# Decoder layer: rotary self-attention, cross-attention and a 4-bit lookup-table linear layer

A Trainium2 kernel in raw Bass, and a series of changes to it. Each change is traced through the code, then its result is given.

The kernel runs a decoder layer in stages that pass activations through DRAM scratch tensors, with one hand-written instruction stream per engine and semaphores as the only order between them. Stage 2 walks 8 batches of 24 sub-steps, three per key-value unit: PE computes scores, the vector engine takes maxima and reciprocals, the scalar engine exponentiates, the Pool engine scales, and PE transposes the result and multiplies it by the values into `OBANK`. `out_unit` copies each finished unit from `OBANK` to `att`, and `att_high` and `att_low` split pairs of units into high and low float32r parts. PE projects those parts with `w_o` one batch later in `WBANK`, spread over the sub-steps, and `add_part` adds the residual and gathers statistics. Each engine trails `scores` by fixed lags, so a wait is safe only if the awaited work does not stand behind it on its own or another engine's queue.

## The inputs

The reference program's inputs, by name, type and shape:

~~~text
x: float32 [8, 256, 1024]
ctx_4096: float32 [8, 256, 1024]
L0_attn_w_qkv: float32 [1024, 1536]
L0_attn_w_o: float32 [1024, 1024]
L0_xattn_Wq: float32 [1024, 1024]
L0_xattn_bq: float32 [1024]
L0_xattn_Wk: float32 [1024, 1024]
L0_xattn_bk: float32 [1024]
L0_ffn_qweight: int32 [8, 1024, 32]
L0_ffn_lut4: float32 [1024, 16]
L0_ffn_lut8: float32 [1024, 256]
L0_ffn_bias: float32 [1024]
~~~

## The kernel

This version passes the check below. Parts that the changes do not touch are left out, as marked.

~~~python
import math
from contextlib import ExitStack
import numpy as np
import concourse.bass as bass
from concourse import mybir
F32, F32R, I32 = mybir.dt.float32, mybir.dt.float32r, mybir.dt.int32
ALU, ACT, AX = mybir.AluOpType, mybir.ActivationFunctionType, mybir.AxisListType
P = 128
BATCH, SEQ, D = 8, 256, 1024
TOK = BATCH * SEQ
TILES = TOK // P
KT = D // P
HEADS, KVH, HD = 32, 8, 32
REP = HEADS // KVH
KCOLS = KVH * HD
QKV = HEADS * HD + 2 * KCOLS
ROPE = HEADS * HD + KCOLS
RB = ROPE // P
BANK = 512
SLOTS = 4
EPS = 1e-5
MASKED = -1e30
BITS, LEVELS = 4, 16
GROUP = 512
GT = GROUP // P
GROUPS = TOK // GROUP
PICKS = 15
ACC_USES = KT + 1 + 2 * GT
CROSS_SCALE = 1.0 / math.sqrt(D)
# ... lines 30 to 35 left out
def decoder_layer(nc, x, ctx_in, w_qkv, w_o, wq, bq, wk, bk, qweight, lut4, bias, rope, out):
    qk_scr = nc.dram_tensor("qk_scr", (2, ROPE, TOK), F32, kind="Internal").ap()
    v_scr = nc.dram_tensor("v_scr", (TOK, KCOLS), F32, kind="Internal").ap()
    x1_scr = nc.dram_tensor("x1_scr", (TOK, D), F32, kind="Internal").ap()
    x2_scr = nc.dram_tensor("x2_scr", (TOK, D), F32, kind="Internal").ap()
    f_scr = nc.dram_tensor("f_scr", (2, D, D), F32, kind="Internal").ap()
# ... lines 42 to 44 left out
    with top:
        def area():
            stack = ExitStack()
            def sb(name, shape, dt=F32):
                return stack.enter_context(nc.sbuf_tensor(name, shape, dt))
            return stack, sb
        def parts(stack, name, shape):
            hi = stack.enter_context(nc.sbuf_tensor(f"{name}_hi", shape, F32R))
            with nc.sbuf_tensor(f"{name}_in", shape, F32) as whole:
                pass
            return hi, stack.enter_context(nc.sbuf_tensor(f"{name}_lo", shape, F32R)), whole
        def sem(name):
            return top.enter_context(nc.semaphore(name))
        def sems(name, n):
            return [sem(f"{name}{i}") for i in range(n)]
        bank = [top.enter_context(nc.psum_tensor(f"bank{i}", [P, BANK], F32)) for i in range(8)]
        def const(name, shape, dt=F32):
            return top.enter_context(nc.sbuf_tensor(name, shape, dt))
# ... lines 63 to 115 left out
        for name, shape in (("pad_wq", [P, 2, KT, D]), ("pad_ctx", [P, GT, D])):
            a3_wk.enter_context(nc.sbuf_tensor(name, shape, F32))
# ... lines 118 to 133 left out
        x2T_hi, x2T_lo = sb("x2T_hi", [P, 2, KT, P], F32R), sb("x2T_lo", [P, 2, KT, P], F32R)
        y3 = sb("y3", [P, 2, D])
        bias_bc = sb("bias_bc", [P, D])
        st3, mv3, rv3 = sb("st3", [P, 2, 2, 6]), sb("mv3", [P, 2, 2]), sb("rv3", [P, 2, 2])
        a5.close()
        consts_step, consts_done, tab_ld = sem("consts_step"), sem("consts_done"), sem("tab_ld")
        w_ld, x_ld = sems("w_ld", KT), sems("x_ld", 2)
        w_hi_ready, w_lo_ready = sem("w_hi_ready"), sem("w_lo_ready")
        xps_ready, xT_hi_ready, xT_lo_ready = sem("xps_ready"), sem("xT_hi_ready"), sem("xT_lo_ready")
        qkv_done, raw_ready, cos_done, sin_done, turned_ready = (
            sems("qkv_done", 3), sems("raw_ready", 3), sems("cos_done", 3), sems("sin_done", 3), sems("turned_ready", 3))
        qps_ready, qT_hi_ready, qT_lo_ready = sems("qps_ready", 3), sem("qT_hi_ready"), sem("qT_lo_ready")
        qhi_st, qlo_st, v_stored = sem("qhi_st"), sem("qlo_st"), sems("v_stored", 2)
        planes_ld, lut_ld, bits_ready, lutx_ready, pick_step = (
            sem("planes_ld"), sem("lut_ld"), sem("bits_ready"), sem("lutx_ready"), sem("pick_step"))
        fps_ready, f_hi_ready, f_lo_ready, f_stored = sem("fps_ready"), sem("f_hi_ready"), sem("f_lo_ready"), sem("f_stored")
        wo_ld, wo_hi_ready, wo_lo_ready = sem("wo_ld"), sem("wo_hi_ready"), sem("wo_lo_ready")
        wq_ld, wq_hi_ready, wq_lo_ready = sem("wq_ld"), sem("wq_hi_ready"), sem("wq_lo_ready")
        unit_ld, s_done, nmax_ready, exp_done, rinv_ready, prob_ready = (
            sems("unit_ld", SLOTS), sem("s_done"), sem("nmax_ready"), sem("exp_done"), sem("rinv_ready"), sem("prob_ready"))
        pT_done, pT_act, pT_dve, pv_done, att_ready, att_hi_ready, att_lo_ready = (
            sem("pT_done"), sem("pT_act"), sem("pT_dve"), sem("pv_done"), sem("att_ready"), sem("att_hi_ready"),
            sem("att_lo_ready"))
        wo_done, wo_pair, y1_part, y1_stats, y1_mv, y1_var, y1_rstd, y1_ready = (
            sem("wo_done"), sem("wo_pair"), sem("y1_part"), sem("y1_stats"), sem("y1_mv"), sem("y1_var"), sem("y1_rstd"), sem("y1_ready"))
        y1_ld, x1_stored = sems("y1_ld", 2), sems("x1_stored", 2)
        wk_ld, b_ld, wk_hi_ready, wk_lo_ready = sems("wk_ld", 2), sem("b_ld"), sem("wk_hi_ready"), sem("wk_lo_ready")
        sel0_ready, bhi_ready, blo_ready, bprod_ready, bpart_ready, bA_done, bA_ready, cps_done, cD_ready = (
            sem("sel0_ready"), sem("bhi_ready"), sem("blo_ready"), sem("bprod_ready"), sem("bpart_ready"), sem("bA_done"),
            sem("bA_ready"), sem("cps_done"), sem("cD_ready"))
        m_done, m_hi_ready, m_lo_ready, u_done, ucol_ready, uhi_ready, upad_ready = (
            sem("m_done"), sem("m_hi_ready"), sem("m_lo_ready"), sem("u_done"), sem("ucol_ready"), sem("uhi_ready"),
            sem("upad_ready"))
        ctx_ld, x1_ld = sems("ctx_ld", 2), sems("x1_ld", GT)
        cps_ready, cps_free, cT_hi_ready = sem("cps_ready"), sem("cps_free"), sem("cT_hi_ready")
        x1ps_ready, x1ps_free, x1T_hi_ready = sem("x1ps_ready"), sem("x1ps_free"), sem("x1T_hi_ready")
        acc_done, acc_free, k_hi_ready, d_hi_ready = sem("acc_done"), sem("acc_free"), sem("k_hi_ready"), sem("d_hi_ready")
        s2_main, s2_done, nmax2_raw, nmax2_ready, exp2_done, rinv2_ready, p2T_done, p2T_ready = (
            sem("s2_main"), sem("s2_done"), sem("nmax2_raw"), sem("nmax2_ready"), sem("exp2_done"), sem("rinv2_ready"),
            sem("p2T_done"), sem("p2T_ready"))
        y2_stats, y2_mv, y2_var, y2_rstd, y2_ready, x2_stored = (
            sem("y2_stats"), sem("y2_mv"), sem("y2_var"), sem("y2_rstd"), sem("y2_ready"), sems("x2_stored", GT))
        f_ld, bias_ld, x2_ld = sem("f_ld"), sem("bias_ld"), sems("x2_ld", 2)
        x2ps_ready, x2T_hi_ready, x2T_lo_ready, x2b_ready, ffn_done = (
            sem("x2ps_ready"), sem("x2T_hi_ready"), sem("x2T_lo_ready"), sem("x2b_ready"), sem("ffn_done"))
        y3_part, y3_stats, y3_mv, y3_var, y3_rstd, y3_ready, out_stored = (
            sem("y3_part"), sem("y3_stats"), sem("y3_mv"), sem("y3_var"), sem("y3_rstd"), sem("y3_ready"),
            sems("out_stored", 2))
        CHUNK_BANK = (bank[0], bank[1], bank[2])
        XPS = (bank[3], bank[4])
        QPS = (bank[5], bank[6], bank[7])
        QBLK = ((0, 4), (4, 8), (8, 10))
        PIECE = (((0, 256, 0), (256, 512, 1)), ((512, 1024, 1),), ((1024, 1280, 1),))
        SUB = 3 * KVH
        LAG = 3
        PV_LAG = LAG + 2
        OUT_LAG = PV_LAG + 1
        SBANK = (bank[0], bank[1], bank[2])
        TBANK = (bank[3], bank[4])
        OBANK = bank[5]
        WBANK = (bank[6], bank[7])
        WO_STEP = 2
        ADD_STEP = {13: (1, 0), 14: (1, 1), 20: (1, 2), 2: (2, 3)}
        RSTD_STEP = {14: (1, 0), 2: (2, 1)}
        NORM_STEP = {16: (1, 0), 4: (2, 1)}
        SPLIT_STEP = {22: (0, 0), 23: (0, 1), 1: (1, 2), 5: (1, 3)}
        Q_TAIL_STEP, F_TAIL_STEP = 2, 8
        WQ_STEP = 10
        def heads_of(pos):
            return (0, 1) if pos == 0 else (2, 3) if pos == 1 else (0, 1, 2, 3)
        def probT_used(b, k):
            return 2 * (KVH * b + k // 3) - (2 if k % 3 == 0 else 1)
        def keys_of(pos):
            return 2 * P if pos < 2 else P
        CPS, X1PS, ACC, SPS = (bank[0], bank[1]), (bank[2], bank[3]), (bank[4], bank[5]), (bank[6], bank[7])
        ROW_SUM = KT - 1
        def key_use(it):
            return it - 1 if it else ACC_USES - 3
        def att_use(t, half, last):
            return KT + 2 * t + half + (1 if t == GT - 1 and not last else 0)
        def use_of(g, i):
            return ACC_USES * g + i + 1
        def acc_bank(a, i):
            return ACC[use_of(a, i) % 2]
        X2PS, YPS = (bank[2], bank[3]), (bank[0], bank[1])
        block = top.enter_context(nc.Block())
        def wait(eng, s, value):
            if not (isinstance(value, int) and value <= 0):
                eng.wait_ge(s, value)
        def wait_alone(eng, s, value):
            wait(eng, s, value)
            eng.nop(nofuse=True)
        @block.sync
        def _(sp):
            def load_x(n, slot):
                sp.dma_start(x_st[:, slot, :], xt[bass.ds(n * P, P), :]).then_inc(x_ld[slot], 16)
            def load_planes(b):
                sp.dma_start(planes[:, :, :], qweight[0:BITS, bass.ds(b * P, P), :].rearrange("q o w -> o q w"))\
                  .then_inc(planes_ld, 16)
            def load_lut(b):
                sp.dma_start(lut[:, :], lut4[bass.ds(b * P, P), :]).then_inc(lut_ld, 16)
            load_x(0, 0)
            for kt in range(KT):
                rows = w_qkv[kt * P:(kt + 1) * P, :]
                sp.dma_start(w_in[:, kt, KCOLS:ROPE], rows[:, 0:HEADS * HD]).then_inc(w_ld[kt], 16)
                ends = w_in[:, kt, :].rearrange("p (s c) -> p s c", c=KCOLS)[:, 0:QKV // KCOLS:QKV // KCOLS - 1, :]
                sp.dma_start(ends, rows[:, HEADS * HD:QKV].rearrange("p (s c) -> p s c", c=KCOLS))\
                  .then_inc(w_ld[kt], 16)
                if kt == 1:
                    load_x(1, 1)
            sp.dma_start(tab[:, :, :, :], rope.rearrange("(j p) t c -> p j t c", p=P)).then_inc(tab_ld, 16)
            load_planes(0)
            load_lut(0)
            for i, v in enumerate((bq, bk)):
                with nc.allow_non_contiguous_dma(reason="two short vectors, once"):
                    sp.dma_start(b_raw[:, i, :], v.rearrange("(t p) -> p t", p=P)).then_inc(b_ld, 16)
            sp.wait_ge(xps_ready, 2)
            load_x(2, 0)
            def store_q(n):
                for i, (t, ready, count, stored) in enumerate(((qT_hi, qT_hi_ready, 3, qhi_st), (qT_lo, qT_lo_ready, 3, qlo_st))):
                    wait_alone(sp, ready, count * n + count)
                    sp.dma_start(qk_scr[i].rearrange("(c p) s -> p c s", p=P)[:, :, bass.ds(n * P, P)],
                                 t[:, :, :].bitcast(F32)).then_inc(stored, 16)
            def store_f(b):
                sp.wait_ge(f_lo_ready, 2 * b + 2)
                for i in range(2):
                    sp.dma_start(f_scr[i].rearrange("(k p) o -> p k o", p=P)[:, :, bass.ds(b * P, P)],
                                 f_out[i].bitcast(F32).rearrange("p (k o) -> p k o", o=P)).then_inc(f_stored, 16)
# ... lines 262 to 308 left out
            def load_y1(b, st):
                if not isinstance(b, int) or b:
                    sp.wait_ge(x1_stored[st], 16 * b)
                sp.dma_start(y1[:, st, :], xt[bass.ds(b * SEQ + st * P, P), :]).then_inc(y1_ld[st], 16)
            def store_x1(b, st):
                sp.wait_ge(y1_ready, 2 * b + st + 1)
                sp.dma_start(x1_scr[bass.ds(b * SEQ + st * P, P), :], y1[:, st, :]).then_inc(x1_stored[st], 16)
# ... lines 316 to 330 left out
            def stage2_batch(b, age, last):
                load_unit(b, 2)
                load_unit(b, 3)
                if age >= 2:
                    store_x1(b - 2, 1)
                load_unit(b, 4)
                if age >= 2:
                    load_y1(b - 1, 1)
                for unit in range(5, KVH):
                    load_unit(b, unit)
                store_x1(b - 1, 0)
                if not last:
                    load_unit(b + 1, 0)
                load_y1(b, 0)
                if not last:
                    load_unit(b + 1, 1)
# ... lines 347 to 350 left out
            def load_wk(m):
                wait(sp, u_done, m - 1)
                sp.dma_start(wk_in[:, m % 2, :, :], wk[:, m * P:(m + 1) * P].rearrange("(t p) c -> p t c", p=P))\
                  .then_inc(wk_ld[m % 2], 16)
            def load_ctx(g, a):
                for t in range(GT):
                    sp.dma_start(ctx_st[:, a, t, :], cx[bass.ds(g * GROUP + t * P, P), :]).then_inc(ctx_ld[a], 16)
            def load_x1(g, t):
                if not isinstance(g, int) or g:
                    sp.wait_ge(x2_stored[t], 16 * g)
                sp.dma_start(x1_st[:, t, :], x1_scr[bass.ds(g * GROUP + t * P, P), :]).then_inc(x1_ld[t], 16)
            def store_x2(g, t):
                sp.wait_ge(y2_ready, GT * g + t + 1)
                sp.dma_start(x2_scr[bass.ds(g * GROUP + t * P, P), :], x1_st[:, t, :]).then_inc(x2_stored[t], 16)
# ... lines 365 to 398 left out
            def next_ctx(g, a):
                sp.wait_ge(acc_done, use_of(g, att_use(GT - 1, 1, False)) + 1)
                load_ctx(g + 2, a)
# ... lines 402 to 424 left out
        def _(pe):
            def product(o, l_hi, l_lo, r_hi, r_lo, first, last):
                nc.tensor.matmul(o, l_hi, r_hi, start=first, stop=False)
                nc.tensor.matmul(o, l_hi, r_lo, start=False, stop=False)
                return nc.tensor.matmul(o, l_lo, r_hi, start=False, stop=last)
# ... lines 430 to 442 left out
            def turn_f(b, banks=XPS):
                pe.wait_ge(pick_step, PICKS * b + PICKS)
                turn(pick[0][:, :].bitcast(F32), banks, fps_ready)
# ... lines 446 to 448 left out
                    def qkv(c, kt):
                        return product(CHUNK_BANK[c][:, :], xT_hi[:, j, kt, :], xT_lo[:, j, kt, :],
                                       w_hi[:, kt, c * BANK:(c + 1) * BANK], w_lo[:, kt, c * BANK:(c + 1) * BANK],
                                       kt == 0, kt == KT - 1)
# ... lines 453 to 491 left out
            def scores(b, k):
                u, pos, unit = SUB * b + k, k % 3, k // 3
                slot, o = unit % SLOTS, SBANK[pos]
                if pos == 0:
# ... lines 496 to 507 left out
            def turn_probs(b, k):
                u, pos = SUB * b + k, k % 3
                pe.wait_ge(prob_ready, u + 1)
                taken(b, k - 2)
# ... lines 512 to 517 left out
            def taken(b, k):
                if isinstance(b, int) and SUB * b + k < 0:
                    return
                unit, pos = KVH * b + k // 3, k % 3
                if pos == 1:
                    pe.wait_ge(pT_dve, unit + 1)
                else:
                    pe.wait_ge(pT_act, 2 * unit + (1 if pos == 0 else 2))
            def weighted(b, k):
                pos, unit = k % 3, k // 3
                if pos == 0:
                    return
                taken(b, k - 1)
                taken(b, k)
                v = vv[unit % SLOTS]
                if pos == 1:
                    wait(pe, att_ready, KVH * b + unit)
                    for t in range(2):
                        for h in range(REP):
                            src = probT[:, (k - 1 + h // 2) % 4, (2 * t + h % 2) * P:(2 * t + h % 2 + 1) * P]
                            mm = nc.tensor.matmul(OBANK[HD * h:HD * (h + 1), P:2 * P], v[:, t, :], src,
                                                  start=t == 0, stop=t == 1, skip_group_check=True)
                else:
                    for h in range(REP):
                        mm = nc.tensor.matmul(OBANK[HD * h:HD * (h + 1), 0:P], v[:, 0, :],
                                              probT[:, k % 4, h * P:(h + 1) * P], start=True, stop=True,
                                              skip_group_check=True)
                mm.then_inc(pv_done, 1)
            WO = [(g, kt, ps) for kts in (range(KT - 2), range(KT - 2, KT)) for g in (0, 1) for kt in kts for ps in range(3)]
            WO += [(g, kt, ps) for g in (2, 3) for kt in range(KT) for ps in range(3)]
            def project(b, part):
                for g, kt, ps in part:
                    st, half = g // 2, g % 2
                    o = WBANK[g % 2]
                    if kt == 0 and ps == 0:
                        wait(pe, y1_part, 4 * b + g - 1)
                    if g == 0 and kt % 2 == 0 and ps == 0:
                        pe.wait_ge(att_lo_ready, 4 * b + kt // 2 + 1)
                    if g == 0 and ps == 0:
                        pe.wait_ge(wo_lo_ready, kt + 1)
                    lt = att_lo if ps == 2 else att_hi
                    rt = wo_lo if ps == 1 else wo_hi
                    mm = nc.tensor.matmul(o[:, :], lt[:, kt, st * P:(st + 1) * P], rt[:, kt, half * BANK:(half + 1) * BANK],
                                          start=kt == 0 and ps == 0, stop=kt == KT - 1 and ps == 2)
                    if kt == KT - 1 and ps == 2:
                        mm.then_inc(wo_done, 1)
                    elif g == 3 and kt % 2 and ps == 2:
                        mm.then_inc(wo_pair, 1)
            def project_step(b, k, age):
                i = k - WO_STEP
                part = WO[len(WO) * (i % SUB) // SUB:len(WO) * (i % SUB + 1) // SUB]
                if i >= 0 and age >= 1:
                    project(b - 1, part)
                if i < 0 and age >= 2:
                    project(b - 2, part)
            def stage2_batch(b, age):
                for k in range(SUB):
                    scores(b, k)
                    project_step(b, k, age)
                    if age == 0 and k == Q_TAIL_STEP:
                        turn_q(TILES - 1, 2)
                    if age == 0 and k == F_TAIL_STEP:
                        pe.wait_ge(qT_lo_ready, 3 * TILES)
                        turn_f(BATCH - 1, WBANK)
                    if age or k >= LAG:
                        late(b, k - LAG, turn_probs)
                    if age or k >= PV_LAG:
                        late(b, k - PV_LAG, weighted)
            def late(b, k, what):
                what(b - 1, k + SUB) if k < 0 else what(b, k)
            stage2_batch(0, 0)
            stage2_batch(1, 1)
            with pe.Fori(2, BATCH) as b:
                stage2_batch(b, 2)
            for k in range(PV_LAG):
                if k < LAG:
                    late(BATCH, k - LAG, turn_probs)
                late(BATCH, k - PV_LAG, weighted)
                if k < WO_STEP:
                    project_step(BATCH, k, 2)
            project(BATCH - 1, WO)
            pe.wait_ge(bpart_ready, 1)
            pe.wait_ge(sel0_ready, 2)
            pe.wait_ge(att_ready, KVH * BATCH)
            nc.tensor.matmul(OBANK[:, 0:1], sel0[:, :], b_part[:, :], start=True, stop=True).then_inc(cps_done, 1)
            def fold(m, slot):
                pe.wait_ge(wk_lo_ready, m + 1)
                for half in range(2):
                    wait(pe, m_lo_ready, 2 * m + half - 3)
                    for dt in range(KT):
                        mm = product(bank[2 * slot + half][:, :], wk_hi[:, slot, dt, :], wk_lo[:, slot, dt, :],
                                     wq_hi[:, dt, half * BANK:(half + 1) * BANK],
                                     wq_lo[:, dt, half * BANK:(half + 1) * BANK], dt == 0, dt == KT - 1)
                    mm.then_inc(m_done, 1)
                if isinstance(m, int) and m == 0:
                    pe.wait_ge(y1_part, 4 * BATCH)
                wait(pe, ucol_ready, m)
                for dt in range(KT):
                    nc.tensor.matmul(bank[6][:, 0:2], wk_hi[:, slot, dt, :], b_hl[:, 0, dt, :], start=dt == 0, stop=False)
                    mm = nc.tensor.matmul(bank[6][:, 0:2], wk_lo[:, slot, dt, :], b_hl[:, 0, dt, :], start=False,
                                          stop=dt == KT - 1)
                mm.then_inc(u_done, 1)
            pe.wait_ge(blo_ready, 1)
            pe.wait_ge(wq_lo_ready, KT)
            fold(0, 0)
            for it in range(KT):
                for dt in range(KT):
                    o = bank[7][:, 2 * it:2 * it + 2]
                    nc.tensor.matmul(o, wq_hi[:, dt, it * P:(it + 1) * P], b_hl[:, 1, dt, :], start=dt == 0, stop=False)
                    mm = nc.tensor.matmul(o, wq_lo[:, dt, it * P:(it + 1) * P], b_hl[:, 1, dt, :], start=False,
                                          stop=dt == KT - 1)
            mm.then_inc(bA_done, 1)
            fold(1, 1)
            with pe.Fori(1, KT // 2) as m2:
                fold(2 * m2, 0)
                fold(2 * m2 + 1, 1)
            def turn_ctx(g, a, kt):
                if kt == 0:
                    pe.wait_ge(ctx_ld[a], GT * 8 * (g - a + 2))
                pe.wait_ge(cps_free, KT * g + kt + 1)
                for t in range(GT):
                    mm = nc.tensor.transpose(CPS[kt % 2][:, t * P:(t + 1) * P], ctx_st[:, a, t, kt * P:(kt + 1) * P], ident[:, :])
                mm.then_inc(cps_ready, 1)
            def turn_x1(g, t):
                pe.wait_ge(x1_ld[t], 16 * g + 16)
                for h in range(2):
                    pe.wait_ge(x1ps_free, 2 * (GT * g + t) + h + 1)
                    for i in range(4):
                        kt = 4 * h + i
                        mm = nc.tensor.transpose(X1PS[h][:, i * P:(i + 1) * P], x1_st[:, t, kt * P:(kt + 1) * P], ident[:, :])
                    mm.then_inc(x1ps_ready, 1)
            def acc_wait(g, i):
                pe.wait_ge(acc_free, use_of(g, i) + 1)
# ... lines 651 to 697 left out
                def ahead(kt):
                    if not last:
                        turn_ctx(g + 1, 1 - a, kt)
# ... lines 701 to 771 left out
        def _(act):
            nc.scalar.preload_act_table(ACT.Exp)
            def copy(o, i):
                return nc.scalar.activation(o, i, ACT.Copy)
            def tile_high(banks, dst, first, ready, done):
                for h in range(2):
                    act.wait_ge(ready, first + h + 1)
                    copy(dst[:, 4 * h:4 * h + 4, :].rearrange("p k s -> p (k s)"), banks[h][:, :]).then_inc(done, 1)
            def x_high(n, slot):
                tile_high(XPS, xT_hi[:, slot, :, :], 2 * n, xps_ready, xT_hi_ready)
# ... lines 782 to 787 left out
            def f_high(b, banks=XPS):
                for h in range(2):
                    act.wait_ge(fps_ready, 2 * b + h + 1)
                    copy(f_out[0][:, h * BANK:(h + 1) * BANK], banks[h][:, :]).then_inc(f_hi_ready, 1)
# ... lines 792 to 826 left out
            def exponent(b, k):
                u, pos = SUB * b + k, k % 3
                act.wait_ge(nmax_ready, u + 1)
                wait(act, pT_done, u - 3)
# ... lines 831 to 836 left out
            def probs_out(b, k):
                u, pos = SUB * b + k, k % 3
                if pos == 1:
                    return
                act.wait_ge(pT_done, u + 1)
                wait(act, pv_done, probT_used(b, k))
                copy(probT[:, k % 4, :], TBANK[k % 2][:, :]).then_inc(pT_act, 1)
            def att_high(b, pair):
# ... lines 845 to 849 left out
                copy(att_hi[:, 2 * pair:2 * pair + 2, :].rearrange("p k s -> p (k s)"),
                     att[:, 2 * pair:2 * pair + 2, :].rearrange("p k s -> p (k s)")).then_inc(att_hi_ready, 1)
            def late(b, k, what):
                what(b - 1, k + SUB) if k < 0 else what(b, k)
            def wq_high(dt):
                one = lambda w: w[:, bass.ds(dt, 1), :]
                copy(one(wq_hi), one(wq_in)).then_inc(wq_hi_ready, 1)
            def stage2_batch(b, age):
                for k in range(SUB):
                    if age == 0:
                        if k >= LAG:
                            probs_out(b, k - LAG)
                        exponent(b, k)
                    else:
                        exponent(b, k)
                        late(b, k - LAG, probs_out)
                    if k in SPLIT_STEP and SPLIT_STEP[k][0] <= age:
                        att_high(b - SPLIT_STEP[k][0], SPLIT_STEP[k][1])
                    if age == 0 and k == Q_TAIL_STEP:
                        q_high(TILES - 1, 2)
                    if age == 0 and k == F_TAIL_STEP:
                        f_high(BATCH - 1, WBANK)
                    if age == 0 and k > KT and k % 2:
                        kt = (k - KT) // 2
                        act.wait_ge(wo_ld, 16 * KT)
                        copy(wo_hi[:, kt, :], wo_in[:, kt, :]).then_inc(wo_hi_ready, 1)
                    if age and k == WQ_STEP:
                        act.wait_ge(wq_ld, 16 * KT)
                        wq_high(b - 1)
            stage2_batch(0, 0)
            stage2_batch(1, 1)
            with act.Fori(2, BATCH) as b:
                stage2_batch(b, 2)
            for k in range(SUB - LAG, SUB):
                probs_out(BATCH - 1, k)
            for pair in (2, 3):
# ... lines 886 to 889 left out
            def wk_high(m, slot, uses):
                act.wait_ge(wk_ld[slot], 16 * uses)
                copy(wk_hi[:, slot, :, :], wk_in[:, slot, :, :]).then_inc(wk_hi_ready, 1)
# ... lines 893 to 911 left out
            def ctx_high(g, kt):
                act.wait_ge(cps_ready, KT * g + kt + 1)
                copy(cT_hi[:, kt, :], CPS[kt % 2][:, :]).then_inc(cT_hi_ready, 1)
            def key_high(g, a, it):
                act.wait_ge(acc_done, use_of(g, key_use(it)) + 1)
                nc.scalar.activation(k_hi[:, it, :], acc_bank(a, key_use(it))[:, :], ACT.Identity, bias=bA[:, it:it + 1])\
                    .then_inc(k_hi_ready, 1)
            def x1_high(g, t):
                if t:
                    act.wait_ge(s2_main, GT * g + t)
                tile_high(X1PS, x1T_hi, 2 * (GT * g + t), x1ps_ready, x1T_hi_ready)
            def exponent2(g, t):
                act.wait_ge(nmax2_ready, GT * g + t + 1)
                nc.scalar.activation(pc[:, t % 2, :], SPS[t % 2][:, 0:SEQ], ACT.Exp, bias=nm2[:, t, 1:2],
                                     scale=CROSS_SCALE, accum_out=rs2[:, t:t + 1]).then_inc(exp2_done, 1)
            def probs_out2(g, t):
                act.wait_ge(p2T_done, GT * g + t + 1)
                copy(pcT[:, t % 2, :, :].rearrange("p i s -> p (i s)"), SPS[t % 2][:, SEQ:2 * SEQ]).then_inc(p2T_ready, 1)
            def cross_group(g, a, last):
                def ahead(kt):
                    if not last:
                        ctx_high(g + 1, kt)
# ... lines 934 to 970 left out
            def x2_high(n, slot):
                tile_high(X2PS, x2T_hi[:, slot, :, :], 2 * n, x2ps_ready, x2T_hi_ready)
# ... lines 973 to 978 left out
        def _(dve):
            def low(o, i, hi):
                return nc.vector.tensor_tensor(o, i, hi.bitcast(F32), ALU.subtract)
# ... lines 982 to 987 left out
            def x_low(n, slot):
                tile_low(XPS, xT_hi[:, slot, :, :], xT_lo[:, slot, :, :], 2 * n, xT_hi_ready, xT_lo_ready)
# ... lines 990 to 996 left out
            def f_low(b, banks=XPS):
                for h in range(2):
                    dve.wait_ge(f_hi_ready, 2 * b + h + 1)
                    cols = slice(h * BANK, (h + 1) * BANK)
                    low(f_out[1][:, cols], banks[h][:, :], f_out[0][:, cols]).then_inc(f_lo_ready, 1)
# ... lines 1002 to 1011 left out
            A, B, C, T = pick
# ... lines 1013 to 1048 left out
                    def go():
                        wait_alone(dve, pick_step, PICKS * b + at)
                        nc.vector.copy_predicated(o[:, :], bits[:, bit, :], other[:, :]).then_inc(pick_step, 1)
# ... lines 1052 to 1088 left out
            def maxima(b, k):
                u, pos = SUB * b + k, k % 3
                dve.wait_ge(s_done, u + 1)
                wait(dve, exp_done, u - 3)
                n, keys = len(heads_of(pos)), keys_of(pos)
                nc.vector.tensor_reduce(nmax[:, k % 4, 0:n], SBANK[pos][:, :].rearrange("p (h t) -> p h t", t=keys),
                                        axis=AX.X, op=ALU.max, negate=True).then_inc(nmax_ready, 1)
            def inverse(b, k):
                u, n = SUB * b + k, len(heads_of(k % 3))
                dve.wait_ge(exp_done, u + 1)
                wait(dve, prob_ready, u - 3)
                nc.vector.reciprocal(rinv[:, k % 4, 0:n], rsum[:, k % 4, 0:n]).then_inc(rinv_ready, 1)
            def probs_out(b, k):
                u, pos = SUB * b + k, k % 3
                if pos == 1:
                    dve.wait_ge(pT_done, u + 1)
                    wait(dve, pv_done, probT_used(b, k))
                    nc.vector.tensor_copy(probT[:, k % 4, :], TBANK[k % 2][:, :]).then_inc(pT_dve, 1)
            def out_unit(b, k, behind):
                unit = k // 3
                if k % 3 == 2:
                    dve.wait_ge(pv_done, 2 * (KVH * b + unit + 1))
                    if behind:
                        dve.wait_ge(att_hi_ready, 4 * (b - 1) + unit // 2 + 1)
                    nc.vector.tensor_copy(att[:, unit, :], OBANK[:, 0:SEQ]).then_inc(att_ready, 1)
            def att_low(b, pair):
                dve.wait_ge(att_hi_ready, 4 * b + pair + 1)
                flat = lambda w: w[:, 2 * pair:2 * pair + 2, :].rearrange("p k s -> p (k s)")
                low(flat(att_lo), flat(att), flat(att_hi)).then_inc(att_lo_ready, 1)
            def add_part(b, g):
                st, half = g // 2, g % 2
                cols = slice(half * BANK, (half + 1) * BANK)
                dve.wait_ge(wo_done, 4 * b + g + 1)
                if half == 0:
                    dve.wait_ge(y1_ld[st], 16 * b + 16)
                nc.vector.tensor_tensor(y1[:, st, cols], WBANK[g % 2][:, :], y1[:, st, cols], ALU.add).then_inc(y1_part, 1)
                dve.wait_ge(y1_part, 4 * b + g + 1)
                nc.vector.bn_stats(st1[:, st, half, :], y1[:, st, cols]).then_inc(y1_stats, 1)
                if half == 1:
                    wait_alone(dve, y1_stats, 4 * b + g + 1)
                    nc.vector.bn_aggr(mv1[:, st, :], st1[:, st, :, :].rearrange("p h s -> p (h s)")).then_inc(y1_mv, 1)
                    dve.wait_ge(y1_mv, 2 * b + st + 1)
                    nc.vector.tensor_scalar_add(rs1[:, st, 0:1], mv1[:, st, 1:2], EPS).then_inc(y1_var, 1)
            def normalise(b, st):
                dve.wait_ge(y1_rstd, 2 * b + st + 1)
                nc.vector.tensor_scalar(y1[:, st, :], y1[:, st, :], mv1[:, st, 0:1], rs1[:, st, 1:2], ALU.subtract,
                                        ALU.mult).then_inc(y1_ready, 1)
            def late(b, k, what, *more):
                what(b - 1, k + SUB, *more) if k < 0 else what(b, k, *more)
            def wq_low(dt):
                one = lambda w: w[:, bass.ds(dt, 1), :]
                dve.wait_ge(wq_hi_ready, dt + 1)
                low(one(wq_lo), one(wq_in), one(wq_hi)).then_inc(wq_lo_ready, 1)
            def stage2_batch(b, age):
                for k in range(SUB):
                    maxima(b, k)
                    if age or k >= 1:
                        late(b, k - 1, inverse)
                    if age or k >= LAG:
                        late(b, k - LAG, probs_out)
                    if k >= OUT_LAG:
                        out_unit(b, k - OUT_LAG, age > 0)
                    elif age:
                        out_unit(b - 1, k - OUT_LAG + SUB, False)
                    if k in SPLIT_STEP and SPLIT_STEP[k][0] <= age:
                        att_low(b - SPLIT_STEP[k][0], SPLIT_STEP[k][1])
                    if age == 0 and k == Q_TAIL_STEP:
                        q_low(TILES - 1, 2)
                        for j in range(2):
                            dve.wait_ge(v_stored[j], 16 * BATCH)
                    if age == 0 and 3 <= k < 3 + len(last_picks):
                        last_picks[k - 3]()
                    if age == 0 and k == F_TAIL_STEP:
                        f_low(BATCH - 1, WBANK)
                    if age == 0 and k > KT and k % 2:
                        kt = (k - KT) // 2
                        dve.wait_ge(wo_hi_ready, kt + 1)
                        low(wo_lo[:, kt, :], wo_in[:, kt, :], wo_hi[:, kt, :]).then_inc(wo_lo_ready, 1)
                    if age and k == WQ_STEP:
                        wq_low(b - 1)
                    if k in ADD_STEP and ADD_STEP[k][0] <= age:
                        add_part(b - ADD_STEP[k][0], ADD_STEP[k][1])
                    if k in NORM_STEP and NORM_STEP[k][0] <= age:
                        normalise(b - NORM_STEP[k][0], NORM_STEP[k][1])
            stage2_batch(0, 0)
            stage2_batch(1, 1)
            with dve.Fori(2, BATCH) as b:
                stage2_batch(b, 2)
            inverse(BATCH - 1, SUB - 1)
            for k in range(SUB, SUB + OUT_LAG):
                if k - LAG < SUB:
                    probs_out(BATCH - 1, k - LAG)
                out_unit(BATCH - 1, k - OUT_LAG, True)
            for pair in (2, 3):
                att_low(BATCH - 1, pair)
            add_part(BATCH - 2, 3)
            normalise(BATCH - 2, 1)
            wq_low(KT - 1)
            dve.wait_ge(b_ld, 32)
            nc.vector.tensor_tensor(b_prod[:, :], b_raw[:, 0, :], b_raw[:, 1, :], ALU.mult).then_inc(bprod_ready, 1)
            dve.wait_ge(bhi_ready, 1)
            low(b_hl[:, :, :, 1], b_raw[:, :, :], b_hl[:, :, :, 0]).then_inc(blo_ready, 1)
            dve.wait_ge(bprod_ready, 1)
            nc.vector.tensor_reduce(b_part[:, :], b_prod[:, :], axis=AX.X, op=ALU.add).then_inc(bpart_ready, 1)
            def wk_low(m, slot):
                dve.wait_ge(wk_hi_ready, m + 1)
                low(wk_lo[:, slot, :, :], wk_in[:, slot, :, :], wk_hi[:, slot, :, :]).then_inc(wk_lo_ready, 1)
            def m_low(m, slot):
                for half in range(2):
                    dve.wait_ge(m_hi_ready, 2 * m + half + 1)
                    row = lambda w: w[:, bass.ds(m, 1), half * BANK:(half + 1) * BANK]
                    low(row(m_lo), bank[2 * slot + half][:, :].unsqueeze(1), row(m_hi)).then_inc(m_lo_ready, 1)
                dve.wait_ge(u_done, m + 1)
                nc.vector.tensor_reduce(u_col[:, bass.ds(m, 1)], bank[6][:, 0:2], axis=AX.X, op=ALU.add)\
                    .then_inc(ucol_ready, 1)
            wk_low(0, 0)
            wk_low(1, 1)
            for g in range(4):
                add_part(BATCH - 1, g)
                if g % 2:
                    normalise(BATCH - 1, g // 2)
            m_low(0, 0)
            dve.wait_ge(bA_done, 1)
            nc.vector.tensor_reduce(bA[:, :], bank[7][:, 0:2 * KT].rearrange("p (t i) -> p t i", i=2), axis=AX.X, op=ALU.add)\
                .then_inc(bA_ready, 1)
            wk_low(2, 0)
            m_low(1, 1)
            wk_low(3, 1)
            with dve.Fori(1, KT // 2 - 1) as m2:
                m_low(2 * m2, 0)
                wk_low(2 * m2 + 2, 0)
                m_low(2 * m2 + 1, 1)
                wk_low(2 * m2 + 3, 1)
            m_low(KT - 2, 0)
            m_low(KT - 1, 1)
            dve.wait_ge(uhi_ready, 1)
            low(u_pad[:, :, 1], u_col[:, :], u_pad[:, :, 0]).then_inc(upad_ready, 1)
            def ctx_low(g, kt):
                dve.wait_ge(cT_hi_ready, KT * g + kt + 1)
                low(cT_lo[:, kt, :], CPS[kt % 2][:, :], cT_hi[:, kt, :]).then_inc(cps_free, 1)
            def block_low(o, sums, bias_col, hi):
                return nc.vector.scalar_tensor_tensor(out=o, in0=sums, scalar=bias_col, in1=hi.bitcast(F32), op0=ALU.add,
                                                      op1=ALU.subtract)
            def key_low(g, a, it):
                dve.wait_ge(k_hi_ready, KT * g + (it if it else KT) + 1)
                block_low(k_lo[:, it, :], acc_bank(a, key_use(it))[:, :], bA[:, it:it + 1], k_hi[:, it, :]).then_inc(acc_free, 1)
            def x1_low(g, t):
                flat = lambda w, h: w[:, 4 * h:4 * h + 4, :].rearrange("p k s -> p (k s)")
# ... lines 1237 to 1260 left out
            def normalise2(g, t):
                dve.wait_ge(y2_rstd, GT * g + t + 1)
                nc.vector.tensor_scalar(x1_st[:, t, :], x1_st[:, t, :], mv2[:, t, 0:1], rv2[:, t, 1:2], ALU.subtract,
                                        ALU.mult).then_inc(y2_ready, 1)
            def cross_group(g, a, last):
                def ahead(kt):
                    if not last:
                        ctx_low(g + 1, kt)
# ... lines 1269 to 1312 left out
            def x2_low(n, slot):
                tile_low(X2PS, x2T_hi[:, slot, :, :], x2T_lo[:, slot, :, :], 2 * n, x2T_hi_ready, x2T_lo_ready)
# ... lines 1315 to 1341 left out
        def _(pool):
# ... lines 1343 to 1385 left out
            def rstd1(b, st):
                pool.wait_ge(y1_var, 2 * b + st + 1)
                nc.gpsimd.tensor_tensor(rs1[:, st, 1:2], rs1[:, st, 0:1], neg_half[:, :], ALU.pow).then_inc(y1_rstd, 1)
            def scale_probs(b, k):
                u, pos = SUB * b + k, k % 3
                n, keys = len(heads_of(pos)), keys_of(pos)
                pool.wait_ge(rinv_ready, u + 1)
# ... lines 1393 to 1395 left out
            def stage2_batch(b, age):
                for k in range(SUB):
                    if k in RSTD_STEP and RSTD_STEP[k][0] <= age:
                        rstd1(b - RSTD_STEP[k][0], RSTD_STEP[k][1])
                    scale_probs(b, k)
# ... lines 1401 to 1419 left out
def kernel(x, ctx_4096, L0_attn_w_qkv, L0_attn_w_o, L0_xattn_Wq, L0_xattn_bq, L0_xattn_Wk, L0_xattn_bk, L0_ffn_qweight,
# ... lines 1421 to 1428 left out
    aps = {name: nc.dram_tensor(name, a.shape, mybir.dt.from_np(a.dtype), kind="ExternalInput").ap()
           for name, a in arrays.items()}
    out = nc.dram_tensor("out", (BATCH, SEQ, D), F32, kind="ExternalOutput").ap()
# ... lines 1432 to 1435 left out
~~~

## The check

Each version is built for the chip and then run in the instruction-level simulator with its race detector on. The run must end, and the outputs must be finite and agree with the reference within bounds. A version can fail by a data race (a PSUM bank conflict among them), a semaphore race, a deadlock, NaN or inf, wrong values, a read of memory that it has not written, or a refusal by the build. The simulator fills memory that was never written with NaN and refuses most reads of bytes that still belong to an earlier tile.

## Change 1, to the kernel above

This one passes the check and is taken as given; a later change starts from it.

~~~diff
--- before.py
+++ after.py
@@ -186,8 +186,6 @@
         PIECE = (((0, 256, 0), (256, 512, 1)), ((512, 1024, 1),), ((1024, 1280, 1),))
         SUB = 3 * KVH
         LAG = 3
-        PV_LAG = LAG + 2
-        OUT_LAG = PV_LAG + 1
         SBANK = (bank[0], bank[1], bank[2])
         TBANK = (bank[3], bank[4])
         OBANK = bank[5]
@@ -196,7 +194,7 @@
         ADD_STEP = {13: (1, 0), 14: (1, 1), 20: (1, 2), 2: (2, 3)}
         RSTD_STEP = {14: (1, 0), 2: (2, 1)}
         NORM_STEP = {16: (1, 0), 4: (2, 1)}
-        SPLIT_STEP = {22: (0, 0), 23: (0, 1), 1: (1, 2), 5: (1, 3)}
+        SPLIT_STEP = {22: (0, 0), 23: (0, 1), 1: (1, 2), 4: (1, 3)}
         Q_TAIL_STEP, F_TAIL_STEP = 2, 8
         WQ_STEP = 10
         def heads_of(pos):
@@ -581,18 +579,18 @@
                         turn_f(BATCH - 1, WBANK)
                     if age or k >= LAG:
                         late(b, k - LAG, turn_probs)
-                    if age or k >= PV_LAG:
-                        late(b, k - PV_LAG, weighted)
+                    if age or k >= LAG + 1:
+                        late(b, k - LAG - 1, weighted)
             def late(b, k, what):
                 what(b - 1, k + SUB) if k < 0 else what(b, k)
             stage2_batch(0, 0)
             stage2_batch(1, 1)
             with pe.Fori(2, BATCH) as b:
                 stage2_batch(b, 2)
-            for k in range(PV_LAG):
+            for k in range(LAG + 1):
                 if k < LAG:
                     late(BATCH, k - LAG, turn_probs)
-                late(BATCH, k - PV_LAG, weighted)
+                late(BATCH, k - LAG - 1, weighted)
                 if k < WO_STEP:
                     project_step(BATCH, k, 2)
             project(BATCH - 1, WO)
@@ -1146,10 +1144,10 @@
                         late(b, k - 1, inverse)
                     if age or k >= LAG:
                         late(b, k - LAG, probs_out)
-                    if k >= OUT_LAG:
-                        out_unit(b, k - OUT_LAG, age > 0)
+                    if k >= LAG + 1:
+                        out_unit(b, k - LAG - 1, age > 0)
                     elif age:
-                        out_unit(b - 1, k - OUT_LAG + SUB, False)
+                        out_unit(b - 1, k - LAG - 1 + SUB, False)
                     if k in SPLIT_STEP and SPLIT_STEP[k][0] <= age:
                         att_low(b - SPLIT_STEP[k][0], SPLIT_STEP[k][1])
                     if age == 0 and k == Q_TAIL_STEP:
@@ -1175,10 +1173,10 @@
             with dve.Fori(2, BATCH) as b:
                 stage2_batch(b, 2)
             inverse(BATCH - 1, SUB - 1)
-            for k in range(SUB, SUB + OUT_LAG):
+            for k in range(SUB, SUB + LAG + 1):
                 if k - LAG < SUB:
                     probs_out(BATCH - 1, k - LAG)
-                out_unit(BATCH - 1, k - OUT_LAG, True)
+                out_unit(BATCH - 1, k - LAG - 1, True)
             for pair in (2, 3):
                 att_low(BATCH - 1, pair)
             add_part(BATCH - 2, 3)
~~~

## Change 2, to the kernel above

~~~diff
--- before.py
+++ after.py
@@ -187,7 +187,7 @@
         SUB = 3 * KVH
         LAG = 3
         PV_LAG = LAG + 2
-        OUT_LAG = PV_LAG + 1
+        OUT_LAG = PV_LAG + 0
         SBANK = (bank[0], bank[1], bank[2])
         TBANK = (bank[3], bank[4])
         OBANK = bank[5]
@@ -196,7 +196,7 @@
         ADD_STEP = {13: (1, 0), 14: (1, 1), 20: (1, 2), 2: (2, 3)}
         RSTD_STEP = {14: (1, 0), 2: (2, 1)}
         NORM_STEP = {16: (1, 0), 4: (2, 1)}
-        SPLIT_STEP = {22: (0, 0), 23: (0, 1), 1: (1, 2), 5: (1, 3)}
+        SPLIT_STEP = {22: (0, 0), 23: (0, 1), 1: (1, 2), 4: (1, 3)}
         Q_TAIL_STEP, F_TAIL_STEP = 2, 8
         WQ_STEP = 10
         def heads_of(pos):
@@ -1144,6 +1144,8 @@
                     maxima(b, k)
                     if age or k >= 1:
                         late(b, k - 1, inverse)
+                    if k in ADD_STEP and ADD_STEP[k][0] <= age:
+                        add_part(b - ADD_STEP[k][0], ADD_STEP[k][1])
                     if age or k >= LAG:
                         late(b, k - LAG, probs_out)
                     if k >= OUT_LAG:
@@ -1166,8 +1168,6 @@
                         low(wo_lo[:, kt, :], wo_in[:, kt, :], wo_hi[:, kt, :]).then_inc(wo_lo_ready, 1)
                     if age and k == WQ_STEP:
                         wq_low(b - 1)
-                    if k in ADD_STEP and ADD_STEP[k][0] <= age:
-                        add_part(b - ADD_STEP[k][0], ADD_STEP[k][1])
                     if k in NORM_STEP and NORM_STEP[k][0] <= age:
                         normalise(b - NORM_STEP[k][0], NORM_STEP[k][1])
             stage2_batch(0, 0)
@@ -1175,10 +1175,10 @@
             with dve.Fori(2, BATCH) as b:
                 stage2_batch(b, 2)
             inverse(BATCH - 1, SUB - 1)
-            for k in range(SUB, SUB + OUT_LAG):
+            for k in range(SUB, SUB + LAG + 1):
                 if k - LAG < SUB:
                     probs_out(BATCH - 1, k - LAG)
-                out_unit(BATCH - 1, k - OUT_LAG, True)
+                out_unit(BATCH - 1, k - LAG - 1, True)
             for pair in (2, 3):
                 att_low(BATCH - 1, pair)
             add_part(BATCH - 2, 3)
~~~

The change sets `OUT_LAG` to 5, splits pair 3 at step 4, calls `add_part` before `probs_out`, and ends the vector engine's tail at `LAG + 1`. Two things are to be checked: whether the loop and shortened tail together run `out_unit` for every sub-step on which it acts, and whether each `add_part`, at its earlier place, waits only for a `wo_done` that PE reaches without the vector work behind it.

In batch 7, loop steps 5 to 23 call `out_unit` for sub-steps 0 to 18, and the tail's k of 24 to 27 gives 20 to 23. Sub-step 19 is called by neither, but 19 % 3 is 1 and `out_unit` has no work there. Units 6 and 7, sub-steps 20 and 23, each run once. The first waits for `pv_done` 126, raised by `weighted` in PE's second tail pass, which needs nothing later from the vector engine than `inverse` of 22 at step 23 and `probs_out` of 19 and `out_unit` of 17 at step 22. In earlier batches unit 7 is copied at step 4 of the next batch, above the `SPLIT_STEP` test, so `att_low` of pair 3 stands behind it.

`WO` has 96 entries, four per PE step from step 2. Its groups end at entries 41, 47, 71 and 95: PE steps 12, 13, 19 and step 1 of the next batch. `add_part` asks one step later, at 13, 14, 20 and 2. Only step 13 has acting work now behind it: `probs_out` of 10 and `out_unit` of 8. Up to the projection of step 12, PE has issued `turn_probs` to sub-step 8 and `weighted` to 6, whose last `att_ready` comes from `out_unit` of 2 at vector step 7. No `add_part` waits on what follows it.

Verdict: it passes the check.

Result: the version passed the check.

## Change 3, to the kernel above

~~~diff
--- before.py
+++ after.py
@@ -187,7 +187,7 @@
         SUB = 3 * KVH
         LAG = 3
         PV_LAG = LAG + 2
-        OUT_LAG = PV_LAG + 1
+        OUT_LAG = PV_LAG + 0
         SBANK = (bank[0], bank[1], bank[2])
         TBANK = (bank[3], bank[4])
         OBANK = bank[5]
@@ -1146,10 +1146,10 @@
                         late(b, k - 1, inverse)
                     if age or k >= LAG:
                         late(b, k - LAG, probs_out)
-                    if k >= OUT_LAG:
-                        out_unit(b, k - OUT_LAG, age > 0)
+                    if k >= LAG + 1:
+                        out_unit(b, k - LAG - 1, age > 0)
                     elif age:
-                        out_unit(b - 1, k - OUT_LAG + SUB, False)
+                        out_unit(b - 1, k - LAG - 1 + SUB, False)
                     if k in SPLIT_STEP and SPLIT_STEP[k][0] <= age:
                         att_low(b - SPLIT_STEP[k][0], SPLIT_STEP[k][1])
                     if age == 0 and k == Q_TAIL_STEP:
~~~

The change sets `OUT_LAG` to 5 for the vector engine's tail and runs `out_unit` at `LAG + 1` inside `stage2_batch`, while PE keeps `weighted` at `PV_LAG`. Two things are to be checked: whether PE can reach the `weighted` behind each `pv_done` wait without vector work queued after that `out_unit`, and whether the loop and the tail together cover every acting `out_unit` exactly once.

`out_unit(b, j)` now stands at vector step j + 4, while `weighted(b, j)` stands at PE step j + 5, one step ahead. PE first issues `scores` of j + 5, which reuses the `SBANK` of j + 2, and `turn_probs` of j + 2, fed by `inverse` at vector step j + 3. `taken` needs vector step j + 2 and scalar step j + 3.

The projection between them asks for new `y1_part` counts at PE steps 2, 6, 14 and 20, given at vector step 20 of the batch before and at steps 2, 13 and 14. The acting `out_unit` at step 12 looks only to PE step 13; the next, at step 15, lies past step 13. Pair 3's `att_lo_ready` is asked at PE step 11 and given at vector step 5. In batch 0, PE's `turn_f` at step 8 needs picks that already precede `f_low` at vector step 8. Nothing asked stands behind the waiting `out_unit`.

For batch 7 the loop calls sub-steps 0 to 19 and the tail, at 5, calls 19 to 23. Sub-step 19 comes twice, but 19 % 3 is 1, so it does nothing. Units 6 and 7 run once each.

Verdict: it passes the check.

Result: the version passed the check.

## Change 4, on top of change 1

~~~diff
--- before.py
+++ after.py
@@ -186,6 +186,8 @@
         PIECE = (((0, 256, 0), (256, 512, 1)), ((512, 1024, 1),), ((1024, 1280, 1),))
         SUB = 3 * KVH
         LAG = 3
+        PV_LAG = LAG + 2
+        OUT_LAG = PV_LAG + 0
         SBANK = (bank[0], bank[1], bank[2])
         TBANK = (bank[3], bank[4])
         OBANK = bank[5]
@@ -1142,12 +1144,14 @@
                     maxima(b, k)
                     if age or k >= 1:
                         late(b, k - 1, inverse)
+                    if k in ADD_STEP and ADD_STEP[k][0] <= age:
+                        add_part(b - ADD_STEP[k][0], ADD_STEP[k][1])
                     if age or k >= LAG:
                         late(b, k - LAG, probs_out)
-                    if k >= LAG + 1:
-                        out_unit(b, k - LAG - 1, age > 0)
+                    if k >= OUT_LAG:
+                        out_unit(b, k - OUT_LAG, age > 0)
                     elif age:
-                        out_unit(b - 1, k - LAG - 1 + SUB, False)
+                        out_unit(b - 1, k - OUT_LAG + SUB, False)
                     if k in SPLIT_STEP and SPLIT_STEP[k][0] <= age:
                         att_low(b - SPLIT_STEP[k][0], SPLIT_STEP[k][1])
                     if age == 0 and k == Q_TAIL_STEP:
@@ -1164,8 +1168,6 @@
                         low(wo_lo[:, kt, :], wo_in[:, kt, :], wo_hi[:, kt, :]).then_inc(wo_lo_ready, 1)
                     if age and k == WQ_STEP:
                         wq_low(b - 1)
-                    if k in ADD_STEP and ADD_STEP[k][0] <= age:
-                        add_part(b - ADD_STEP[k][0], ADD_STEP[k][1])
                     if k in NORM_STEP and NORM_STEP[k][0] <= age:
                         normalise(b - NORM_STEP[k][0], NORM_STEP[k][1])
             stage2_batch(0, 0)
~~~

The change delays `out_unit` in the vector engine's loop to a new `OUT_LAG` of 5, leaves its tail and PE's `weighted` at `LAG + 1`, and calls `add_part` before `probs_out`. Two things are to be checked: whether each `att_ready` that `weighted` awaits comes from an `out_unit` not itself waiting on that `weighted`, and whether every acting `out_unit` runs exactly once across loop and tail.

`weighted(b, j)` with `pos == 1` stands at PE step j + 4 and waits for the preceding unit's `att_ready`. That unit's copy is `out_unit(b, j - 2)`, now at vector step j + 3. The copy itself waits for `weighted(b, j - 2)` at PE step j + 2, an earlier matmul group, so the two waits form a chain and no circle. `probs_out` of j, which `taken` asks for, precedes the copy in that same vector step.

`add_part` in front of `probs_out` does not disturb this. Its `wo_done` counts are raised at PE steps 12, 13, 19 and 1, and it asks at 13, 14, 20 and 2. Before the projection of PE step 12, the latest `att_ready` asked is by `weighted` of 7, given by `out_unit` of 5 at vector step 10.

For batch 7 the loop calls `out_unit` for 0 to 18, and the tail, at `LAG + 1`, for 20 to 23. Sub-step 19 is left out, where `k % 3` is 1 and nothing would run. In earlier batches, steps 0 to 4 of the next batch call 19 to 23, so unit 7 is stored at step 4, above the `SPLIT_STEP` test that splits pair 3. Every acting call runs once.

Verdict: it passes the check.

Result: the version passed the check.

## Change 5, to the kernel above

~~~diff
--- before.py
+++ after.py
@@ -187,7 +187,7 @@
         SUB = 3 * KVH
         LAG = 3
         PV_LAG = LAG + 2
-        OUT_LAG = PV_LAG + 1
+        OUT_LAG = PV_LAG + 0
         SBANK = (bank[0], bank[1], bank[2])
         TBANK = (bank[3], bank[4])
         OBANK = bank[5]
@@ -196,7 +196,7 @@
         ADD_STEP = {13: (1, 0), 14: (1, 1), 20: (1, 2), 2: (2, 3)}
         RSTD_STEP = {14: (1, 0), 2: (2, 1)}
         NORM_STEP = {16: (1, 0), 4: (2, 1)}
-        SPLIT_STEP = {22: (0, 0), 23: (0, 1), 1: (1, 2), 5: (1, 3)}
+        SPLIT_STEP = {22: (0, 0), 23: (0, 1), 1: (1, 2), 4: (1, 3)}
         Q_TAIL_STEP, F_TAIL_STEP = 2, 8
         WQ_STEP = 10
         def heads_of(pos):
@@ -1144,6 +1144,8 @@
                     maxima(b, k)
                     if age or k >= 1:
                         late(b, k - 1, inverse)
+                    if k in ADD_STEP and ADD_STEP[k][0] <= age:
+                        add_part(b - ADD_STEP[k][0], ADD_STEP[k][1])
                     if age or k >= LAG:
                         late(b, k - LAG, probs_out)
                     if k >= OUT_LAG:
@@ -1166,8 +1168,6 @@
                         low(wo_lo[:, kt, :], wo_in[:, kt, :], wo_hi[:, kt, :]).then_inc(wo_lo_ready, 1)
                     if age and k == WQ_STEP:
                         wq_low(b - 1)
-                    if k in ADD_STEP and ADD_STEP[k][0] <= age:
-                        add_part(b - ADD_STEP[k][0], ADD_STEP[k][1])
                     if k in NORM_STEP and NORM_STEP[k][0] <= age:
                         normalise(b - NORM_STEP[k][0], NORM_STEP[k][1])
             stage2_batch(0, 0)
~~~

The change sets `OUT_LAG` to 5 in the loop and tail, moves the split of pair 3 to step 4, and calls `add_part` before `probs_out` and `out_unit`. Two things are to be checked: whether the previous batch's last `out_unit` precedes `att_low` of pair 3 at step 4, and whether each moved `add_part` finds its `wo_done` reachable without the vector work now behind it.

With `OUT_LAG` 5, the `elif age` arm at step 4 calls `out_unit(b - 1, 23, False)`, since 4 − 5 + 24 is 23. The line stands above the `SPLIT_STEP` test in the same step, so the copy of unit 7 is queued before `att_low(b - 1, 3)`. Its `pv_done` comes from `weighted(b - 1, 23)` at PE step 4, which asks only for `probs_out` of 22 and 23, at steps 1 and 2. `att_high` can then run, and `att_low` finds its count.

Four of the 96 `WO` entries run per PE step from step 2, so `wo_done` rises at entries 41, 47, 71 and 95: PE steps 12, 13, 19 and step 1 of the next batch. `add_part` asks at 13, 14, 20 and 2. At 14, 20 and 2, `probs_out` and `out_unit` have nothing to do for their sub-steps. At 13 they handle sub-steps 10 and 8, but the projection of PE step 12 follows only `turn_probs` up to 8 and `weighted` up to 6. Each `wo_done` is reached without the vector work behind.

Verdict: it passes the check.

Result: the version passed the check.

## Change 6, to the kernel above

~~~diff
--- before.py
+++ after.py
@@ -196,7 +196,7 @@
         ADD_STEP = {13: (1, 0), 14: (1, 1), 20: (1, 2), 2: (2, 3)}
         RSTD_STEP = {14: (1, 0), 2: (2, 1)}
         NORM_STEP = {16: (1, 0), 4: (2, 1)}
-        SPLIT_STEP = {22: (0, 0), 23: (0, 1), 1: (1, 2), 5: (1, 3)}
+        SPLIT_STEP = {22: (0, 0), 23: (0, 1), 1: (1, 2), 6: (1, 3)}
         Q_TAIL_STEP, F_TAIL_STEP = 2, 8
         WQ_STEP = 10
         def heads_of(pos):
~~~

The change moves the split of the previous batch's pair 3, in `att_high` and `att_low`, from step 5 to step 6. Two things are to be checked: whether `att_lo_ready` for pair 3 is raised without depending on PE work behind the `project` that waits for it, and whether pair 3 of `att` is split before `out_unit` overwrites it for the next batch.

PE asks for pair 3 in `project` at `g == 0`, `kt == 6`, which is entry 36 of `WO`. Four entries run per PE step from step 2, so the wait for `att_lo_ready` 4·b + 4 falls at PE step 11. `att_low` raises it at vector step 6, after `out_unit` has stored unit 7 at step 5, where 5 − 6 + 24 is 23. Up to that point the vector engine asks PE for nothing beyond step 6: `maxima` needs `scores` of 6, `probs_out` looks at sub-step 3, and unit 7 needs `weighted` at PE step 4. The count stands five PE steps before it is asked for.

Units 6 and 7 of the next batch are sub-steps 20 and 23, so `out_unit` rewrites pair 3 at steps 2 and 5 of the batch after. The split at step 6 lies 20 vector steps ahead of the first of these. `att_low` itself waits for `att_hi_ready`, so the scalar engine's read is complete too, and the vector engine's own read is covered by `att_lo_ready`, which PE waits for at step 11 before it raises the `pv_done` that the overwriting `out_unit` awaits. For the last batch, the tail's `out_unit` also waits for `att_hi_ready` 28.

Verdict: it passes the check.

Result: the version passed the check.

## Change 7, on top of change 5

~~~diff
--- before.py
+++ after.py
@@ -589,10 +589,10 @@
             stage2_batch(1, 1)
             with pe.Fori(2, BATCH) as b:
                 stage2_batch(b, 2)
-            for k in range(PV_LAG):
+            for k in range(LAG + 1):
                 if k < LAG:
                     late(BATCH, k - LAG, turn_probs)
-                late(BATCH, k - PV_LAG, weighted)
+                late(BATCH, k - LAG - 1, weighted)
                 if k < WO_STEP:
                     project_step(BATCH, k, 2)
             project(BATCH - 1, WO)
~~~

The change shortens PE's tail after stage 2 to `LAG + 1` steps and calls `weighted` there at a distance of `LAG + 1`, while the loop keeps `PV_LAG`. Two things are to be checked: whether loop and tail together issue every acting `weighted` of the last batch exactly once, so that `pv_done` reaches the counts `out_unit` awaits, and whether each tail `weighted` follows the `turn_probs` it depends on.

PE's loop in batch 7 calls `weighted` at `PV_LAG` 5, so steps 5 to 23 cover sub-steps 0 to 18. The tail now has four passes at a distance of 4: sub-steps 20 to 23. Sub-step 19 is in neither, and 19 % 3 is 1, so it is the acting `pos == 1` call of unit 6, with its own `pv_done`.

After sub-step 17, `pv_done` stands at 124, two for each of 62 units. `weighted(7, 20)` raises it to 125. The vector tail's `out_unit(7, 20)` waits for 2·(56 + 6 + 1), that is 126, and `att_ready` stays at 62. PE's next acting call, `weighted(7, 22)`, waits for `att_ready` 63 before it may reuse `OBANK`. PE waits for that copy and the copy for one more `pv_done`, which only `weighted` raises, and PE is parked inside it. The circle is closed.

The tail's order is otherwise right: `turn_probs` of 21, 22 and 23 are in passes 0, 1 and 2, ahead of `weighted` of 22 and 23 in passes 2 and 3. The omitted sub-step alone deadlocks the kernel.

Verdict: it deadlocks.

Result: the version deadlocked.

~~~text
DeadlockException: Deadlock detected!
simulate(): machine quiescent with 40 timeline(s) still parked — deadlock:
  core 0 I-3266: parked on DeviceAcquire { device: Engine { engine: PE, component: WAIT_STAGE }, role: OTHER, parts: DeviceParts { mask: 65535, mode: 0 } }
  core 0 I-3266: parked on SemWait { wait: SyncWait { sync_type: semaphore, id: 170, ant_name: Some("att_ready"), wait_mode: sem_ge_imm, wait_value: Some(63), wait_reg: None }, receive_overhead_ns: 29 }
  core 0 I-3267: parked on DeviceAcquire { device: Engine { engine: PE, component: WAIT_STAGE }, role: OTHER, parts: DeviceParts { mask: 65535, mode: 0 } }
  core 0 I-3268: parked on DeviceAcquire { device: Engine { engine: PE, component: WAIT_STAGE }, role: OTHER, parts: DeviceParts { mask: 65535, mode: 0 } }
[cut]
~~~
